# A change to a kernel

A Trainium2 kernel in raw Bass. Each change is traced through the code before it is run; then its result is given, and at the end why.

## The inputs

From the reference program:

~~~python
kernel_name = 'mk_perceiver_d2_seqx_r2_b63b6f'
~~~

The reference program's inputs, by name, type and shape:

~~~text
x: float32 [2, 128, 512]
ctx_1024: float32 [2, 2048, 512]
L0_xattn_Wq: float32 [512, 1024]
L0_xattn_bq: float32 [1024]
L0_xattn_Wk: float32 [512, 1024]
L0_xattn_bk: float32 [1024]
L0_xattn_Wv: float32 [512, 1024]
L0_xattn_bv: float32 [1024]
L0_xattn_Wo: float32 [1024, 512]
L0_xattn_bo: float32 [512]
L0_xattn_ln_gamma: float32 [512]
L0_xattn_ln_beta: float32 [512]
L0_attn_Wq: float32 [512, 512]
L0_attn_Wk: float32 [512, 512]
L0_attn_Wv: float32 [512, 512]
L0_attn_Wo: float32 [512, 512]
L0_attn_Wg: float32 [512, 512]
L0_attn_Wgk: float32 [512, 16]
L0_attn_Wb: float32 [512, 16]
L0_attn_bb: float32 [16]
L0_attn_A_log: float32 [16]
L0_attn_conv_q_w: float32 [512, 4]
L0_attn_conv_k_w: float32 [512, 4]
L0_attn_conv_v_w: float32 [512, 4]
L0_attn_gnorm_w: float32 [32]
L0_attn_dt_bias: float32 [16]
L0_ffn_gate_w: float32 [8, 512]
L0_ffn_w1: float32 [8, 2048, 512]
L0_ffn_w2: float32 [8, 512, 2048]
L0_ffn_w3: float32 [8, 2048, 512]
L1_xattn_Wq: float32 [512, 512]
L1_xattn_Wkv: float32 [64, 512]
L1_xattn_Wc: float32 [512, 512]
L1_attn_Wq: float32 [512, 512]
L1_attn_bq: float32 [512]
L1_attn_Wk: float32 [512, 512]
L1_attn_bk: float32 [512]
L1_attn_Wv: float32 [512, 512]
L1_attn_bv: float32 [512]
L1_attn_Wo: float32 [512, 512]
L1_attn_bo: float32 [512]
L1_ffn_w1_w: float32 [2048, 512]
L1_ffn_w1_s: float32 [2048]
L1_ffn_w2_w: float32 [2048, 512]
L1_ffn_w2_s: float32 [2048]
L1_ffn_h1_w: float32 [2048, 2048]
L1_ffn_h1_s: float32 [2048]
L1_ffn_h2_w: float32 [2048, 2048]
L1_ffn_h2_s: float32 [2048]
L1_ffn_w3_w: float32 [512, 2048]
L1_ffn_w3_s: float32 [512]
~~~

## The kernel

This version passes the check below. Parts that the changes do not touch are left out, as marked.

~~~python
from contextlib import ExitStack
import numpy as np
import concourse.bass as bass
from concourse import mybir
P = 128
B = 2
D = 512
C = D // P
T = B * P
CTX = 2048
KB = CTX // 512
KC = CTX // P
H = 16
PAIRS = H // 2
DK = D // H
TAPS = 4
E = 8
F = 2048
FQ = F // 512
# ... lines 20 to 25 left out
BLK_MOE = 5
BLK_X1 = BLK_MOE + E * FQ * 3
BLK_LIN = BLK_X1 + 2
# ... lines 29 to 38 left out
CONST_NAMES = ["ident", "le", "gt", "past", "fold", "upto", "after", "ropec", "ropes",
               "partner", "iota", "sums", "heads0", "heads1", "heads2", "heads3"]
CONST_WIDTH = {"after": DK}
CONST, NCONST = {}, 0
# ... lines 43 to 58 left out
def constants():
    r, c = np.indices((P, P))
    t = {"ident": r == c, "le": r <= c, "gt": r > c}
# ... lines 62 to 81 left out
def build(nc, x, ctxT, ctx_rows, wq, wk, wv, wo, stream, small, cols, rows, consts, out):
# ... lines 83 to 87 left out
    with ExitStack() as ctx:
        def sb(name, shape, dt=fp32):
            return ctx.enter_context(nc.sbuf_tensor(name, shape, dt))
# ... lines 91 to 95 left out
        cst = sb("cst", [P, NCONST])
# ... lines 97 to 112 left out
        psum = ctx.enter_context(nc.psum_tensor("psum", [P, 8, 512], fp32))
        def C_(name, w=P):
            return cst[:, CONST[name]:CONST[name] + w]
# ... lines 116 to 167 left out
        def need(pe, k, more_rounds=None):
            turn = 16 * (k // RING + 1)
            pe.wait_ge(blk_arrived[k % RING], turn if more_rounds is None else more_rounds * 16 + turn)
        def link(dve, ins, count=[0]):
            count[0] += 1
            ins.then_inc(v_chain, 1)
            dve.wait_ge(v_chain, count[0])
        def link_a(act, ins, count=[0]):
            count[0] += 1
            ins.then_inc(a_chain, 1)
            act.wait_ge(a_chain, count[0])
        def norm_stats_dve(dve, n):
            for b in range(B):
                ins = nc.vector.bn_stats(stats[:, b, :], x_res[:, b, :])
                if b == B - 1:
                    link(dve, ins)
            for b in range(B):
                nc.vector.bn_aggr(mv[:, b, :], stats[:, b, :]).then_inc(ln_var, 1)
            dve.wait_ge(ln_std, n + 1)
            link(dve, nc.vector.reciprocal(rstd[:, :], std[:, :]))
            for b in range(B):
                nc.vector.tensor_scalar(xn[:, b, :], x_res[:, b, :], mv[:, b, 0:1], rstd[:, b:b + 1],
                                        ALU.subtract, ALU.mult).then_inc(xn_ready, 1)
        def norm_dve(dve, n):
            norm_stats_dve(dve, n)
            norm_turned_dve(dve, n)
        def norm_turned_dve(dve, n):
            dve.wait_ge(xnT_filled, 2 * n + 1)
            nc.vector.tensor_copy(xnT[:, :, 0:P], psum[:, 0, :].rearrange("p (c t) -> p c t", c=C)).then_inc(xnT_v, 1)
        def norm_std_act(act, n):
            act.wait_ge(ln_var, 2 * n + 2)
            nc.scalar.activation(std[:, :], mv[:, :, 1], ACT.Sqrt, bias=epst[:, 0:1]).then_inc(ln_std, 1)
        def norm_act(act, n):
            norm_std_act(act, n)
            norm_turned_act(act, n)
# ... lines 203 to 209 stand in the diff
                    last = nc.tensor.transpose(psum[:, b, c * P:(c + 1) * P], xn[:, b, c * P:(c + 1) * P], C_("ident"))
                last.then_inc(xnT_filled, 1)
            pe.wait_ge(xnT_v, n + 1)
            pe.wait_ge(xnT_a, n + 1)
        PARTS = ((0, 0), (0, 1), (1, 0))
        def lo_part(out, v, hi):
            return nc.vector.tensor_tensor(out, v, hi.bitcast(fp32), ALU.subtract)
        ctxT_sb = [[view((b * KB + kb) * C * 512, C, 512) for kb in range(KB)] for b in range(B)]
        NU = B * PAIRS
        SLOTS = 12
        cx = [[view(i * C * CTX + kb * C * 512, C, 512, one_pass=True) for kb in range(KB)] for i in range(2)]
        cx_in = [view(C * CTX + kb * C * 512, C, 512) for kb in range(KB)]
        o = B * C * CTX
        kT = [view(o + i * CTX, CTX) for i in range(2)]
        o += 2 * CTX
        pT = [view(o + h * CTX, KC, P) for h in range(2)]
        o += 2 * CTX
        attnT = view(o, PAIRS, T)
        o += PAIRS * T
        wq_sb = view(o, C, P)
        o += C * P
        W3 = 3 * P // 2
        wk_sb = [view(o + i * C * W3, C, W3, one_pass=True) for i in range(2)]
        o += 2 * C * W3
        wk_in = view(o, C, W3)
        o += C * W3
# ... lines 236 to 294 left out
        def pv_bank(j):
            return 7 if j < NU - 1 else 4
        def project_k(pe, n, kb):
# ... lines 298 to 300 left out
            bank = psum[:, kv_bank(n, item), :]
            w = slice(0, P) if kb < KB // 2 else slice(P // 2, W3)
            for wp, xp in ((0, 0), (1, 0), (0, 1)):
# ... lines 304 to 307 left out
                for c in range(C):
# ... lines 309 to 312 left out
                    last = nc.tensor.matmul(bank, wk_sb[wp][:, c, w], cx[xp][kb][:, c, :],
# ... lines 314 to 319 left out
        def project_v(pe, g, parts=range(2)):
            m, i, n = g // 8, g % 8, g // 4
            item = f"v{g % 4}"
            bank = psum[:, kv_bank(n, item), :]
# ... lines 324 to 327 left out
            for q in parts:
                kc = 2 * i + q
                for wp, xp in ((0, 0), (1, 0), (0, 1)):
                    for c in range(C):
                        if c % 2 == 0:
                            pe.wait_ge(ctx_lo if xp else ctx_hi, ctx_count(m // 4, kc // 4, c // 2))
                        last = nc.tensor.matmul(bank[:, q * T:(q + 1) * T], cx[xp][kc // 4][:, c, kc % 4 * P:(kc % 4 + 1) * P],
# ... lines 335 to 346 left out
        def scores(pe, j, h):
            if 2 * j + h:
                pe.wait_ge(scores_out, 2 * (2 * j + h))
            if h == 0:
                pe.wait_ge(kv_evac, kv(j, "k3"))
                pe.wait_ge(q_ready, j + 1)
            for kc in range(KC // 2):
                for half in range(2):
                    a = 64 * (h if half == 0 else 1 - h)
                    k0 = (half * KC // 2 + kc) * P
                    last = nc.tensor.matmul(psum[:, 2 * half + kc // 4, kc % 4 * P:kc % 4 * P + P], kT[j % 2][a:a + 64, k0:k0 + P],
                                            qT[a:a + 64, j % 2, half, :], start=True, stop=True)
            last.then_inc(scores_ready, 1)
        def turn_max(pe, j, h):
            if h == 0 and j + 1 < NU:
                pe.wait_ge(q_ready, j + 2)
            pe.wait_ge(smax_ready, 2 * j + h + 1)
            nc.tensor.transpose(psum[:, SIDE_BANK, 3 * P:4 * P], tmax[:, 0:P], C_("ident")).then_inc(smax_moved, 1)
        def spread_max(pe, j, h):
            pe.wait_ge(mdiag_ready, 2 * j + h + 1)
            nc.tensor.matmul(psum[:, SPREAD_BANK, 0:P], ones[:, :], mdiag[:, :], start=True, stop=True).then_inc(smax_moved, 1)
        def mix_values(pe, j):
            m = j // 2
            pe.wait_ge(kv_evac, kv(2 * m + 1, "v3"))
            for kc in range(KC):
                if kc == 0 or kc == KC // 2:
                    pe.wait_ge(exp_ready, 4 * j + 3 + (kc > 0))
                for h in range(2):
# ... lines 375 to 380 stand in the diff
                                        start=True, stop=True)
            last.then_inc(pv_done, 1)
        def out_proj(pe, b, pairs):
            for hp in pairs:
                last = nc.tensor.matmul(psum[:, OUT_BANK[b], :], attnT[:, hp, b * P:(b + 1) * P],
                                        wo_sb[hp // 4][:, hp % 4, :], start=hp == 0, stop=hp == PAIRS - 1)
            return last
        def cross0_pe(pe):
            project_k(pe, 0, 0)
            project_v(pe, 0)
            project_v(pe, 1)
            project_k(pe, 0, 1)
            project_v(pe, 2)
            project_v(pe, 3)
            pe.wait_ge(x_loaded, 32)
            norm_pe(pe, 0)
            project_q(pe, 0)
            project_k(pe, 0, 2)
            project_k(pe, 0, 3)
            pe.wait_ge(cst_loaded, 16)
            for j in range(NU - 1):
                n = j + 1
                scores(pe, j, 0)
                project_k(pe, n, 0)
                scores(pe, j, 1)
                project_q(pe, n)
                project_v(pe, 4 * n, (0,))
# ... lines 408 to 418 left out
            j = NU - 1
            scores(pe, j, 0)
            pe.wait_ge(wo_arrived, 32)
            out_proj(pe, 0, range(0, 3))
            scores(pe, j, 1)
            out_proj(pe, 0, range(3, 5))
            pe.wait_ge(head_done, NU - 1)
# ... lines 426 to 429 left out
            pe.wait_ge(scores_out, 4 * NU)
# ... lines 431 to 436 left out
            pe.wait_ge(head_done, NU)
# ... lines 438 to 462 left out
        def spread_dve(dve, j, h):
            dve.wait_ge(smax_moved, 4 * j + 2 * h + 1)
            link(dve, nc.vector.reduce_max(smax[:, :], psum[:, SIDE_BANK, 3 * P:4 * P], AX.X))
            nc.vector.tensor_scalar(mdiag, C_("ident"), smax[:, 0:1], None, ALU.mult).then_inc(mdiag_ready, 1)
# ... lines 467 to 501 left out
        def cross0_dve(dve):
# ... lines 503 to 518 left out
            for j in range(NU):
# ... lines 520 to 523 left out
                if n < NU:
# ... lines 525 to 532 left out
                if n == NU:
# ... lines 534 to 544 left out
                if j % 2 == 0 and j < NU - 2:
# ... lines 546 to 549 left out
                if n + 1 < NU:
                    split_wk_dve(dve, n + 1)
            heads_dve(dve, NU - 1)
            dve.wait_ge(x0_filled, 2)
            out_norm_dve(dve, 1)
        def split_wk_act(act, n):
# ... lines 556 to 558 left out
            nc.scalar.copy(wk_sb[0], wk_in).then_inc(wk_hi, 1)
        def split_wv_act(act, m):
            act.wait_ge(wv_arrived, m * 16 + 16)
            nc.scalar.copy(wv_sb[0], wv_in[:, :, :]).then_inc(wv_hi, 1)
        def split_ctx_act(act, b, kb):
            act.wait_ge(ctx_arrived[kb], b * 16 + 16)
            nc.scalar.copy(cx[0][kb], cx_in[kb]).then_inc(ctx_hi, 1)
# ... lines 566 to 572 left out
        def evac_v_act(act, g):
            item = f"v{g % 4}"
            act.wait_ge(kv_filled, kv(g // 4, item))
            nc.scalar.copy(vslot(g), psum[:, kv_bank(g // 4, item), :].rearrange("p (q n) -> p q n", q=2)).then_inc(kv_evac, 1)
        def scores_act(act, j, h):
# ... lines 578 to 580 left out
            for i in range(2):
                nc.scalar.copy(pT[h][:, i * KC // 2:(i + 1) * KC // 2, :].rearrange("p q t -> p (q t)"),
# ... lines 583 to 588 left out
        def cross0_act(act):
            split_wk_act(act, 0)
            for i, c in enumerate(HALVES):
                act.wait_ge(ctx_half if i else ctx_arrived[0], 16)
                nc.scalar.copy(cx[0][0][:, c, :], cx_in[0][:, c, :]).then_inc(ctx_hi, 1)
# ... lines 594 to 609 left out
            for j in range(NU):
                n = j + 1
                scores_act(act, j, 0)
                if n < NU:
                    evac_k_act(act, n, 0)
                scores_act(act, j, 1)
                if n == NU:
# ... lines 617 to 629 left out
                if j % 2 == 0 and j < NU - 2:
# ... lines 631 to 638 left out
                if n + 1 < NU:
# ... lines 640 to 756 left out
        def bank4(i):
            return psum[:, i, :].rearrange("p (a t) -> p a t", a=4)
# ... lines 759 to 785 left out
        def project_mix(pe, m, cc, c):
            if cc == c == 0:
                need(pe, BLK_MIX + m)
# ... lines 789 to 794 left out
        def turn_mix(pe, m, bank):
            pe.wait_ge(mix_silu, m + 1)
            for i in range(2):
                last = nc.tensor.matmul(psum[:, bank + i, :], C_("partner"), yc_flat[:, m * W + i * 512:m * W + (i + 1) * 512],
                                        start=True, stop=True)
            last.then_inc(turn_filled, 1)
        def tile_products(bank):
            for g in range(G):
                for a in range(NT):
                    for i in range(4):
                        k = krot[tile_rows(i), g // B, g % B, tile_rows(a)]
                        o = g % 4 * P + a * DK
                        last = nc.tensor.matmul(psum[tile_rows(i), bank + g // 4, o:o + DK], k, k, start=True, stop=True)
# ... lines 808 to 815 left out
        def place(v, bank):
            for a in range(NT):
                for i in range(4):
                    last = nc.tensor.matmul(psum[tile_rows(i), bank, a * G:(a + 1) * G], C_("ident")[:, tile_rows(a)],
                                            v.rearrange("p (b c i) -> p i c b", b=B, i=4)[:, i, :, :], start=True, stop=True)
            return last
        def mixer_pe(pe):
# ... lines 823 to 833 left out
            for k in range(2):
                nc.tensor.matmul(psum[:, k, :], fold_r[0:DK, :], past_r[0:DK, 0:DK].unsqueeze(1).to_broadcast([DK, P // 8, DK]),
                                 start=True, stop=False)
                for g in range(4 * k, 4 * k + 4):
                    h = g % B * H + 4 * (g // B)
                    last = nc.tensor.matmul(psum[:, k, g % 4 * P:g % 4 * P + P], later_g[:, h:h + 4, :], C_("upto"),
# ... lines 840 to 861 left out
            for n in range(G):
# ... lines 863 to 865 left out
                nc.tensor.matmul(psum[:, n % 4, :], C_("gt"), four(gm, n), start=True, stop=False)
# ... lines 867 to 922 left out
            for b in range(B):
                for cc in range(C):
                    nc.tensor.matmul(psum[0:H, 4 * b + 1, 0:P], C_("sums")[:, (C + cc) * H:(C + cc + 1) * H], sq[:, 1, cc, b, :],
                                     start=cc == 0, stop=False)
                pe.wait_ge(osq_ready, b + 1)
                for cc in range(C):
                    last = nc.tensor.matmul(psum[0:H, 4 * b + 1, 0:P], C_("sums")[:, cc * H:(cc + 1) * H], osq[:, b, cc, :],
                                            start=False, stop=cc == C - 1)
                last.then_inc(ms_filled, 1)
            for b in range(B):
                pe.wait_ge(rs_ready, b + 1)
                for cc in range(C):
                    last = nc.tensor.matmul(psum[:, 4 * b + 1, cc * P:(cc + 1) * P], C_(f"heads{cc}")[0:H, :], rs[0:H, b * P:(b + 1) * P],
                                            start=True, stop=True)
                last.then_inc(bc_filled, 1)
            need(pe, BLK_MIX + 4)
# ... lines 939 to 944 left out
        def evac_mix_act(act, m, cc):
# ... lines 946 to 948 left out
            nc.scalar.copy(xpad[:, n, :, TAPS - 1:], v)
            nc.scalar.activation(yc[:, n, :, :], v, ACT.Identity,
                                 scale=K_("convw", (CONV_OF[m] * C + cc) * TAPS + TAPS - 1)).then_inc(mix_evac, 1)
        def silu_mix_act(act, m):
            act.wait_ge(conv, (TAPS - 1) * C * (m + 1))
            nc.scalar.activation(yc_flat[:, m * W:(m + 1) * W], yc_flat[:, m * W:(m + 1) * W], ACT.Silu).then_inc(mix_silu, 1)
        def square_mix_act(act, i, m):
            act.wait_ge(mix_silu, m + 1)
            nc.scalar.activation(sq[:, i, :, :, :], yc[:, C * m:C * (m + 1), :, :], ACT.Square).then_inc(sq_ready, 1)
        def mixer_act(act):
            norm_act(act, 1)
            nc.scalar.copy(fold_r[0:DK, :], C_("fold")[0:DK, :]).then_inc(past_ready, 1)
            nc.scalar.copy(past_r, C_("past")).then_inc(past_ready, 1)
            nc.scalar.copy(ident_r, C_("ident")).then_inc(past_ready, 1)
            act.wait_ge(mix_z, 2)
            nc.scalar.activation(ez[:, :, :], za[:, :, :], ACT.Exp, scale=-1.0).then_inc(mix_gates, 1)
            nc.scalar.activation(alog[:, :], R_("mix_alog"), ACT.Exp).then_inc(mix_gates, 1)
            act.wait_ge(mix_gates, 2)
            nc.scalar.activation(zl[:, :, :], ez[:, :, 0:H], ACT.Ln, bias=1.0).then_inc(mix_gates, 1)
            for cc in range(C):
                evac_mix_act(act, 0, cc)
            silu_mix_act(act, 0)
            square_mix_act(act, 0, 0)
            act.wait_ge(decd_filled, 1)
            nc.scalar.activation(decd, psum[:, 0:2, :].rearrange("p k (n r) -> p (k n) r", r=DK), ACT.Exp, scale=-1.0).then_inc(decd_exp, 1)
            act.wait_ge(ss_ready, 1)
            nc.scalar.activation(nk[:, :], sk[:, :], ACT.Sqrt).then_inc(nk_ready, 1)
            for h in range(BH):
                ins = nc.scalar.activation(gm[:, h, :], C_("le"), ACT.Identity, scale=by_head(gdec[:, :, :])[:, h:h + 1])
                if h % 4 == 3:
# ... lines 979 to 989 stand in the diff
            for i in range(2):
                wait_mix_chunk(act, 3, 2 * i + 1)
                nc.scalar.activation(gsT[:, 2 * i:2 * i + 2, :, :], psum[:, 6 + i, :].rearrange("p (c b t) -> p c b t", c=2, b=B),
                                     ACT.Silu).then_inc(mix_gs, 1)
            for b in range(B):
                act.wait_ge(qk_filled, b + 1)
                heads = qk[:, b * H:(b + 1) * H, :].rearrange("p (c i) t -> p i c t", i=4)
                for i in range(4):
                    nc.scalar.copy(heads[:, i, :, :], bank4(4 * b + i)).then_inc(qk_copied, 1)
            for b in range(B):
                act.wait_ge(o_filled, b + 1)
                nc.scalar.activation(osq[:, b, :, :], bank4(4 * b), ACT.Square).then_inc(osq_ready, 1)
            for b in range(B):
                act.wait_ge(ms_filled, b + 1)
                nc.scalar.activation(oroot[0:H, b * P:(b + 1) * P], psum[0:H, 4 * b + 1, 0:P], ACT.Sqrt, bias=epst[0:H, 2:3]).then_inc(ms_root, 1)
        def conv_mix_dve(dve, m, half):
            for n in range(2):
                dve.wait_ge(mix_evac, C * m + 2 * half + n + 1)
            first = (TAPS - 1) * 2 * (2 * m + half)
            for tap in range(TAPS - 1):
                for n in range(2):
                    cc = 2 * half + n
                    w = K_("convw", (CONV_OF[m] * C + cc) * TAPS + tap)
                    if tap:
                        dve.wait_ge(conv, first + 2 * (tap - 1) + n + 1)
                    y = yc[:, C * m + cc, :, :]
                    nc.vector.scalar_tensor_tensor(y, xpad[:, C * m + cc, :, tap:tap + P], w, y, ALU.mult, ALU.add).then_inc(conv, 1)
        def rope_start_dve(dve, m, rot):
            dve.wait_ge(mix_silu, m + 1)
            nc.vector.tensor_tensor(rot.rearrange("p c b t -> p (c b) t"), yc[:, C * m:C * (m + 1), :, :].rearrange("p c b t -> p (c b) t"),
                                    per_row(C_("ropec"), C * B), ALU.mult)
        def rope_dve(dve, n, rot, bank):
            dve.wait_ge(turn_filled, n + 1)
            link(dve, nc.vector.tensor_tensor(rturn, psum[:, bank:bank + 2, :].rearrange("p a (n t) -> p (a n) t", t=P),
                                              per_row(C_("ropes"), C * B), ALU.mult))
# ... lines 1025 to 1063 left out
        def mixer_dve(dve):
# ... lines 1065 to 1077 left out
            nc.vector.tensor_tensor(later_g, per_row(C_("after", DK), BH), per_elem(by_head(gdec[:, :, :]), DK), ALU.mult).then_inc(later_g_ready, 1)
# ... lines 1079 to 1125 left out
            for b in range(B):
# ... lines 1127 to 1129 left out
                nc.vector.scalar_tensor_tensor(t1[:, :, b, :], bank4(4 * b), gcol[:, 0:1], gsT[:, :, b, :], ALU.mult, ALU.mult)
# ... lines 1131 to 1133 left out
            for b in range(B):
                dve.wait_ge(bc_filled, b + 1)
                nc.vector.tensor_tensor(yT[:, :, b * P:(b + 1) * P], bank4(4 * b + 1), t1[:, :, b, :], ALU.mult).then_inc(y_ready, 1)
            nc.vector.tensor_scalar(slots[:, :], C_("iota"), 1 - FAR_SLOT, None, ALU.add)
# ... lines 1138 to 1176 left out
        acc_upd = sem("acc_upd")
        wcur_ready = sem("wcur_ready")
        overfull_known = sem("overfull_known")
        norm_hi = sem("norm_hi")
        norm_lo = sem("norm_lo")
        sel_ready = sem("sel_ready")
        xg_filled = sem("xg_filled")
        xg_ready = sem("xg_ready")
        selT_filled = sem("selT_filled")
        selT_ready = sem("selT_ready")
        moe_hi = sem("moe_hi")
        moe_lo = sem("moe_lo")
        moe_used = sem("moe_used")
        g_silu = silu_ready
        g_hid = hid_free
        hT_filled = up_filled
        hT_hi = wcur_ready
        hT_lo = sem("hT_lo")
        y_evac = sem("y_evac")
        scatter_filled = sem("scatter_filled")
        xg_lo = sem("xg_lo")
        moe_added = sem("moe_added")
        def experts_pe(pe):
            norm_pe(pe, 2)
            for b in range(B):
                for c in range(C):
# ... lines 1203 to 1208 stand in the diff
            nc.tensor.matmul(psum[:, 7, E:3 * E], every, chosen[:, 0:1, :].to_broadcast([P, 2, E]), start=True, stop=False)
            nc.tensor.matmul(psum[:, 7, 2 * E:3 * E], every, chosen[:, 1, :], start=False, stop=False)
            nc.tensor.matmul(psum[:, 7, 0:E], C_("le"), chosen[:, 0, :], start=False, stop=False)
            nc.tensor.matmul(psum[:, 7, E:2 * E], C_("le"), chosen[:, 1, :], start=False, stop=True).then_inc(gate_filled, 1)
            pe.wait_ge(norm_lo, 1)
            for g in range(2):
                pe.wait_ge(sel_ready, g + 1)
                for i, xp in enumerate(xn_parts):
                    for c in range(C):
                        if g:
                            pe.wait_ge(xg_lo if i else xg_ready, c + 1)
                        elif i == 1 and c == C - 1:
                            pe.wait_ge(overfull_known, 1)
                        for b in range(B):
                            last = nc.tensor.matmul(psum[:, 4 * i + c, :], xp[:, b, c * P:(c + 1) * P],
                                                    sel[:, b, 4 * g:4 * g + 4, :], start=b == 0, stop=b == 1)
                        last.then_inc(xg_filled, 1)
            pe.wait_ge(overfull_known, 1)
            most = pe.value_load(overfull[0:1, 0:1], min_val=0, max_val=T)
            with pe.If(most < P + 1):
                gathered_experts_pe(pe)
            with pe.Else():
                dense_experts_pe(pe)
        def up_ready(eng, e, u, i, f):
            if f < 3:
                eng.wait_ge(up_filled, e * (6 * FQ) + (6 * u + 3 * i + f + 1))
            else:
                eng.wait_ge(blk_used, e * NEXP + (BLK_MOE + MOE_POS[u, i] + 1))
        def dense_experts_pe(pe):
            with pe.Fori(0, E) as e:
                for q, (u, i) in enumerate(MOE_ORDER):
                    k = BLK_MOE + q
                    need(pe, k, e * (NEXP // RING))
# ... lines 1242 to 1257 left out
        def gathered_experts_pe(pe):
            def turn_sel(pe):
                pe.wait_ge(sel_ready, 3)
                for e in range(E):
                    if e == 4:
                        pe.wait_ge(selT_ready, 2)
                    for b in range(B):
                        o = (e % 2) * T + b * P
                        last = nc.tensor.transpose(psum[:, 6 + e // 2 % 2, o:o + P], selw[:, b, e, :], C_("ident"))
# ... lines 1267 to 1311 left out
            def turn_hid(pe, t):
# ... lines 1313 to 1315 left out
                for f in range(4):
                    last = nc.tensor.transpose(psum[:, 4, f * P:(f + 1) * P], hsb[t % 2][:, f * P:(f + 1) * P], C_("ident"))
# ... lines 1318 to 1332 left out
        def split_hi_moe(act, p):
# ... lines 1334 to 1337 left out
            nc.scalar.copy(mwhi[p % MB], ring[k % RING][:, :]).then_inc(moe_hi, 1)
# ... lines 1339 to 1344 left out
        def experts_act(act):
# ... lines 1346 to 1349 left out
            nc.scalar.copy(xn_parts[0], xn[:, :, :]).then_inc(norm_hi, 1)
            for g in range(2):
                for c in range(C):
                    act.wait_ge(xg_filled, 8 * g + c + 1)
                    nc.scalar.copy(xg[0][:, c, 4 * g:4 * g + 4, :], bank4(c)).then_inc(xg_ready, 1)
# ... lines 1355 to 1367 left out
        def gathered_experts_act(act):
            for e in range(E):
                for q, (u, i) in enumerate(MOE_ORDER):
# ... lines 1371 to 1376 left out
                    if e == 0 and q == 1:
                        for n in range(4):
                            act.wait_ge(selT_filled, n + 1)
                            nc.scalar.copy(selT[:, 2 * n:2 * n + 2, :],
                                           psum[:, 6 + n % 2, :].rearrange("p (e t) -> p e t", e=2)).then_inc(selT_ready, 1)
                    if q in MOE_TURN:
                        act.wait_ge(hT_filled, e * FQ + MOE_TURN[q] + 1)
                        nc.scalar.copy(hT[MOE_TURN[q]][0], bank4(4)).then_inc(hT_hi, 1)
                    if q == NEXP - 1:
                        act.wait_ge(moe_used, p + 1)
                        nc.scalar.copy(yexp[:, :], psum[:, 5, :]).then_inc(y_evac, 1)
                    if p + MB < E * NEXP:
                        split_hi_moe(act, p + MB)
        def gates_dve(dve):
# ... lines 1391 to 1430 left out
            for h in range(2):
                for c in range(C):
                    dve.wait_ge(xg_filled, 8 * h + C + c + 1)
                    nc.vector.tensor_copy(xg[1][:, c, 4 * h:4 * h + 4, :], bank4(4 + c)).then_inc(xg_lo, 1)
# ... lines 1435 to 1476 left out
        def gathered_experts_dve(dve):
            nc.vector.memset(wcur[:, :], 0.0).then_inc(blk_used, MB)
            flat = lambda v: v.rearrange("p b e s -> p (b e) s")
            dve.wait_ge(sel_ready, 2)
            dve.wait_ge(acc_upd, 1)
            nc.vector.tensor_tensor(flat(selw), flat(sel).bitcast(fp32), per_elem(gt["weight"][:, :, :].rearrange("p b e -> p (b e)"), P),
                                    ALU.mult).then_inc(sel_ready, 1)
            for e in range(E):
                for q, (u, i) in enumerate(MOE_ORDER):
                    p, t = e * NEXP + q, e * FQ + u
                    if i == 1:
                        dve.wait_ge(g_silu, t + 1)
                        dve.wait_ge(moe_used, p + 1)
                        nc.vector.tensor_tensor(hsb[t % 2], ssilu[t % 2], psum[:, 2 + t % 2, :], ALU.mult).then_inc(g_hid, 1)
                    if q in MOE_TURN:
                        v = MOE_TURN[q]
                        dve.wait_ge(hT_hi, e * FQ + v + 1)
                        nc.vector.tensor_tensor(hT[v][1], bank4(4), hT[v][0].bitcast(fp32), ALU.subtract).then_inc(hT_lo, 1)
                    if p + MB < E * NEXP:
                        split_lo_moe(dve, p + MB)
            dve.wait_ge(scatter_filled, E)
            nc.vector.tensor_tensor(x_res[:, :, :], x_res[:, :, :], psum[:, 6:8, :], ALU.add).then_inc(moe_added, 1)
        qpT = view(16384, C, T)
        mem = view(17408, B, D)
        memT = view(18432, C, T)
        mkz = view(19456, B, 4, P)
        la = view(20480, B, H, P)
        laT = view(24576, B, H, P)
# ... lines 1505 to 1510 stand in the diff
        nlm = sb("nlm", [P, B, H])
        ls = sb("ls", [P, B, H])
        ctx_back = [sem(f"ctx_back{b}") for b in range(B)]
        x1_proj = sem("x1_proj")
        qp_ready = sem("qp_ready")
        pick_scores = sem("pick_scores")
        top_found = sem("top_found")
        at_found = sem("at_found")
        picked = sem("picked")
        mem_arrived = [sem(f"mem_arrived{b}") for b in range(B)]
        memT_filled = sem("memT_filled")
        memT_ready = sem("memT_ready")
        mkv_filled = sem("mkv_filled")
        mkz_ready = sem("mkz_ready")
        mv_ready = sem("mv_ready")
        la_filled = sem("la_filled")
        lm_ready = sem("lm_ready")
        la_exp = sem("la_exp")
        la_ready = sem("la_ready")
        laT_filled = sem("laT_filled")
        laT_ready = sem("laT_ready")
        x1o_filled = sem("x1o_filled")
        x1o_ready = sem("x1o_ready")
        PICK_BANK = (4, 0)
        MEM_BANK, MK_BANK, MV_BANK = (4, 0), (6, 1), (7, 2)
        X1_BANK = (5, 6)
        LA_SCALE = float(1.0 / np.sqrt(DK).astype(np.float32))
        def cross1_pe(pe):
            norm_pe(pe, 3)
            need(pe, BLK_X1)
            for ec in range(C):
                for c in range(C):
                    last = nc.tensor.matmul(psum[:, 2 + ec // 2, (ec % 2) * T:(ec % 2) * T + T],
                                            block(BLK_X1)[:, c, ec * P:(ec + 1) * P], xnT[:, c, :],
                                            start=c == 0, stop=c == C - 1)
                if ec % 2:
                    last.then_inc(x1_proj if ec == 1 else blk_used, 1)
            pe.wait_ge(qp_ready, 2)
            def pick_part(b, parts):
                for n in parts:
                    kb, c = n // C, n % C
                    last = nc.tensor.matmul(psum[:, PICK_BANK[b] + kb, :], qpT[:, c, b * P:(b + 1) * P],
                                            ctxT_sb[b][kb][:, c, :], start=c == 0, stop=c == C - 1)
                return last
            def turn_mem(b):
                pe.wait_ge(mem_arrived[b], 16)
                for c in range(C):
                    last = nc.tensor.transpose(psum[:, MEM_BANK[b], c * P:(c + 1) * P], mem[:, b, c * P:(c + 1) * P], C_("ident"))
                last.then_inc(memT_filled, 1)
            def project_mem(b):
                pe.wait_ge(memT_ready, b + 1)
                for c in range(C):
                    last = nc.tensor.matmul(psum[:, MK_BANK[b], 0:P], S_("x1_k")[:, c, :], memT[:, c, b * P:(b + 1) * P],
                                            start=c == 0, stop=c == C - 1)
                last.then_inc(mkv_filled, 1)
                for c in range(C):
                    last = nc.tensor.matmul(psum[:, MV_BANK[b], 0:DK], memT[:, c, b * P:(b + 1) * P], S_("x1_v")[:, c, :],
                                            start=c == 0, stop=c == C - 1)
                last.then_inc(mkv_filled, 1)
            def logits(b):
                pe.wait_ge(mkz_ready, b + 1)
                pe.wait_ge(mv_ready, b + 1)
                for j in range(C):
                    nc.tensor.matmul(psum[:, PICK_BANK[b] + j, :], qpT[:, j, b * P:(b + 1) * P], mkz[:, b, :, :],
                                     start=True, stop=True).then_inc(la_filled, 1)
            def turn_la(b, j):
                pe.wait_ge(la_ready, C * b + j + 1)
                for i in range(4):
                    last = nc.tensor.transpose(psum[:, PICK_BANK[b] + j, i * P:(i + 1) * P], la[:, b, 4 * j + i, :], C_("ident"))
                last.then_inc(laT_filled, 1)
            def mix_mem(b, j, out):
                pe.wait_ge(laT_ready, C * b + j + 1)
                for i in range(4):
                    last = nc.tensor.matmul(out[DK * i:DK * i + DK, :], mvt[:, b, :], laT[:, b, 4 * j + i, :], start=True, stop=True)
                return last
            def out_x1(b, c):
# ... lines 1587 to 1600 stand in the diff
            for j in range(C):
                turn_la(0, j)
# ... lines 1603 to 1619 stand in the diff
        def cross1_act(act):
            norm_act(act, 3)
            for i in range(2):
                if i == 0:
                    act.wait_ge(x1_proj, 1)
                else:
                    act.wait_ge(blk_used, BLK_X1 + 1)
                nc.scalar.copy(qpT[:, 2 * i:2 * i + 2, :], psum[:, 2 + i, :].rearrange("p (c t) -> p c t", c=2)).then_inc(qp_ready, 1)
            def copy_mem(b):
                act.wait_ge(memT_filled, b + 1)
                nc.scalar.copy(memT[:, :, b * P:(b + 1) * P], bank4(MEM_BANK[b])).then_inc(memT_ready, 1)
            def copy_mv(b):
                act.wait_ge(mkv_filled, 2 * b + 2)
                nc.scalar.copy(mvt[:, b, :], psum[:, MV_BANK[b], 0:DK]).then_inc(mv_ready, 1)
            def exp_la(b, j):
                act.wait_ge(lm_ready, C * b + j + 1)
                for i in range(4):
                    h = 4 * j + i
                    ins = nc.scalar.activation(la[:, b, h, :], psum[:, PICK_BANK[b] + j, i * P:(i + 1) * P], ACT.Exp,
                                               bias=nlm[:, b, h:h + 1], scale=LA_SCALE, accum_out=ls[:, b, h:h + 1])
                ins.then_inc(la_exp, 1)
            copy_mem(0)
            copy_mv(0)
            exp_la(0, 0)
            exp_la(0, 1)
            copy_mem(1)
            exp_la(0, 2)
            copy_mv(1)
# ... lines 1648 to 1667 stand in the diff
                nc.vector.tensor_scalar(pick[b][:, :], at8[b][:, 0:1], b * CTX, None, ALU.add).then_inc(picked, 1)
            def spread_mk(b):
                dve.wait_ge(mkv_filled, 2 * b + 1)
                nc.vector.tensor_tensor(mkz[:, b, :, :], per_row(psum[:, MK_BANK[b], 0:P], 4),
                                        per_elem(K_("headmask", 0, 4), P), ALU.mult).then_inc(mkz_ready, 1)
            def largest_la(b, j):
                dve.wait_ge(la_filled, C * b + j + 1)
                heads = slice(4 * j, 4 * j + 4)
                link(dve, nc.vector.reduce_max(lm[:, b, heads], bank4(PICK_BANK[b] + j), AX.X))
                nc.vector.tensor_scalar(nlm[:, b, heads], lm[:, b, heads], -LA_SCALE, None, ALU.mult).then_inc(lm_ready, 1)
            def scale_la(b, j):
                dve.wait_ge(la_exp, C * b + j + 1)
                heads = slice(4 * j, 4 * j + 4)
                link(dve, nc.vector.reciprocal(ls[:, b, heads], ls[:, b, heads]))
                nc.vector.tensor_tensor(la[:, b, heads, :], la[:, b, heads, :], per_elem(ls[:, b, heads], P), ALU.mult).then_inc(la_ready, 1)
            def copy_laT(b, j):
                dve.wait_ge(laT_filled, C * b + j + 1)
                nc.vector.tensor_copy(laT[:, b, 4 * j:4 * j + 4, :], bank4(PICK_BANK[b] + j)).then_inc(laT_ready, 1)
            pick_dve(0)
            spread_mk(0)
            pick_dve(1)
            for j in range(C):
                largest_la(0, j)
            scale_la(0, 0)
            spread_mk(1)
            scale_la(0, 1)
            largest_la(1, 0)
            largest_la(1, 1)
            scale_la(0, 2)
            largest_la(1, 2)
            largest_la(1, 3)
            scale_la(0, 3)
            for j in range(C):
                copy_laT(0, j)
# ... lines 1702 to 1712 stand in the diff
            link(dve, nc.vector.tensor_tensor(x_res[:, 1, :], x_res[:, 1, :], psum[:, X1_BANK[1], :], ALU.add))
        lz = view(0, 3, C, T)
        le = view(3 * C * T, 2, C, T)
        lqk = view(5 * C * T, 2, C, T)
        lkv = view(7 * C * T, C * B, P)
        lden = view(8 * C * T, C * B, P)
        lvT = view(9 * C * T, C, T)
        ly = view(10 * C * T, B, D)
        lkvs = sb("lkvs", [P, C * B])
        lks = sb("lks", [P, C * B])
        LIN_Q_BANK = (2, 3, 4, 5)
        lin_filled = sem("lin_filled")
        lmin_ready = sem("lmin_ready")
        lexp_ready = sem("lexp_ready")
        lv_ready = sem("lv_ready")
        ly_ready = sem("ly_ready")
        lgelu = sem("lgelu")
        def linear_pe(pe):
            norm_pe(pe, 4)
            for m in range(3):
                need(pe, BLK_LIN + m)
                for cc in range(C):
                    out = psum[:, LIN_Q_BANK[cc], 0:T] if m == 2 else psum[:, 4 + 2 * m + cc // 2, (cc % 2) * T:(cc % 2) * T + T]
                    if m == 2 and cc == 2:
                        pe.wait_ge(lexp_ready, 1)
                    for c in range(C):
# ... lines 1739 to 1741 left out
            need(pe, BLK_LIN + 3)
# ... lines 1743 to 1826 left out
        fsilu = view(o, 4, T)
        o += 4 * T
        fhid = view(o, 4, T)
        o += 4 * T
        fy = view(o, B, D)
        NFFN = NBLK - BLK_W12
        w_hi = sem("w_hi")
        w_lo = sem("w_lo")
        ffn_filled = sem("ffn_filled")
        ffn_act = sem("ffn_act")
        ffn_hi = sem("ffn_hi")
        ffn_lo = sem("ffn_lo")
        def split_hi(act, j, reg=None):
            k = BLK_W12 + j
            if reg is None:
                act.wait_ge(blk_arrived[k % RING], 16 * (k // RING + 1))
                if j >= 2:
                    act.wait_ge(blk_used, k - 1)
            else:
                act.wait_ge(blk_arrived[k % RING], reg * 16 + 16 * (k // RING + 1))
                act.wait_ge(blk_used, reg * RING + (k - 1))
            nc.scalar.copy(whi[j % 2], ring[k % RING][:, :]).then_inc(w_hi, 1)
        def split_lo(dve, j, reg=None):
            dve.wait_ge(w_hi, j + 1 if reg is None else reg * RING + (j + 1))
            nc.vector.tensor_tensor(wlo[j % 2], ring[(BLK_W12 + j) % RING][:, :], whi[j % 2].bitcast(fp32),
                                    ALU.subtract).then_inc(w_lo, 1)
        def parts_ready(pe, j, reg=None):
# ... lines 1854 to 1864 stand in the diff
                j, f = n // 2, n % 4
                if n % 2 == 0:
                    parts_ready(pe, j)
                    w = [v[j % 2].rearrange("p (c i n) -> p c i n", c=C, i=2) for v in (whi, wlo)]
                if n >= 4:
                    pe.wait_ge(ffn_lo, n - 3)
                for i in range(2):
                    for c in range(C):
                        for wp, xp in PARTS:
                            last = nc.tensor.matmul(psum[:, f, i * T:(i + 1) * T], w[wp][:, c, i, (n % 2) * P:(n % 2 + 1) * P],
                                                    fxT[xp][:, c, :], start=c == wp == xp == 0, stop=c == C - 1 and wp == 1)
                last.then_inc(blk_used if n % 2 else ffn_filled, 1)
            for layer, src in enumerate((heven, hodd)):
                j0 = FC // 2 + layer * FC
                with pe.Fori(0, FC // RING) as it:
                    for s in range(RING):
                        j = j0 + s
                        parts_ready(pe, j, it)
                        w = [v[j % 2].rearrange("p (c n) -> p c n", c=FC) for v in (whi, wlo)]
                        pe.wait_ge(ffn_act, it * RING + (FC * (layer + 1) + s - 3))
                        for c in range(FC):
                            if c == 0:
                                pe.wait_ge(ffn_lo, FC * (layer + 1) - 1)
                            if c == FC - 1:
                                pe.wait_ge(ffn_lo, FC * (layer + 1))
                            for wp, xp in PARTS:
                                last = nc.tensor.matmul(psum[:, 4 + s, 0:T], w[wp][:, c, :], src[xp][:, c, :],
# ... lines 1892 to 1906 left out
        def ffn_scalar(act):
            norm_std_act(act, 5)
            split_hi(act, 1)
            for b in range(B):
                act.wait_ge(xnT_filled, 2 * 5 + b + 1)
                nc.scalar.copy(fxT[0][:, :, b * P:(b + 1) * P], psum[:, b, :].rearrange("p (c t) -> p c t", c=C)).then_inc(norm_hi, 1)
# ... lines 1913 to 1918 left out
            for layer, (dst, name) in enumerate(((hodd, "h1_s"), (heven, "h2_s"))):
                j0, done = FC // 2 + layer * FC, FC * (layer + 1)
                with act.Fori(0, FC // RING) as it:
                    for s in range(RING):
# ... lines 1923 to 1928 left out
                        nc.scalar.copy(dst[0][:, ds(it * RING + s, 1), :], fhid[:, s:s + 1, :]).then_inc(ffn_hi, 1)
# ... lines 1930 to 1963 left out
        def _(sp):
# ... lines 1965 to 1984 left out
            sp.dma_start(C_("ident"), consts[:, 0:P]).then_inc(x_loaded, 16)
# ... lines 1986 to 1992 left out
            sp.dma_start(cst[:, P:], consts[:, P:]).then_inc(cst_loaded, 16)
# ... lines 1994 to 1997 left out
            for j in range(NU - 1):
                n = j + 1
                if n + 1 < NU:
# ... lines 2001 to 2010 left out
                if n == NU - 1:
# ... lines 2012 to 2015 left out
                if n + 1 < NU:
# ... lines 2017 to 2023 left out
            sp.wait_ge(kv_filled, kv(NU - 1, "v3"))
            dma_block(sp, MIX_ORDER[0], BLK_MIX)
            sp.wait_ge(pv_done, NU - 2)
            dma_block(sp, MIX_ORDER[2], BLK_MIX + 2)
            sp.wait_ge(pv_done, NU)
# ... lines 2029 to 2035 left out
            turns = (NBLK - BLK_X1) // RING
            with sp.Fori(0, turns) as i:
                for s in range(RING):
                    dma_block(sp, ds(i * RING + (BLK_X1 + s), 1), BLK_X1 + s, used=i * RING + (BLK_X1 + s - RING + 1))
            for k in range(BLK_X1 + turns * RING, NBLK):
# ... lines 2041 to 2045 left out
        def _(gp):
# ... lines 2047 to 2049 left out
            for b in range(B):
                for kb in range(KB):
                    if b == 0 and kb < 2:
                        gp.wait_ge(blk_used, BLK_X1 - 8 + 4 * kb)
# ... lines 2054 to 2061 left out
        def _(act):
# ... lines 2063 to 2069 left out
        def _(dve):
# ... lines 2071 to 2077 left out
        def _(pe):
# ... lines 2079 to 2143 left out
~~~

## The check

Each version is built for the chip and then run in the instruction-level simulator with its race detector on. The run must end, and the outputs must be finite and agree with the reference within bounds. A version can fail by a data race, a semaphore race, a deadlock, NaN or inf, wrong values, a read of memory that it has not written, or a refusal by the build. The simulator fills memory that was never written with NaN and refuses most reads of bytes that still belong to an earlier tile. The race detector takes semaphore waits and drains, with what follows from them, as order. Queue order serves between TensorE's matmuls and transposes, except in the row-tile case below; on another engine it does not order a compute instruction's write after an earlier compute instruction's read, whatever the distance. It also counts as data races, when nothing orders them, two engines on one PSUM bank and 32-partition quadrant, reads included; two matmuls from different row tiles of one tiling mode into one bank and quadrant; and two Pool instructions in which different Q7 cores both read or both write the same 16 partitions, the cores being counted from each operand's start partition. A wait on an engine's compute instruction covers its earlier compute instructions. Most reads of SBUF or PSUM bytes last written under another tensor's name are refused, padding included.

## Change 1, to the kernel above

~~~diff
--- before.py
+++ after.py
@@ -203,7 +203,13 @@
         def norm_turned_act(act, n):
             act.wait_ge(xnT_filled, 2 * n + 2)
             nc.scalar.copy(xnT[:, :, P:T], psum[:, 1, :].rearrange("p (c t) -> p c t", c=C)).then_inc(xnT_a, 1)
+        def keep_clock(pe, bank, n):
+            for _ in range(n):
+                nc.tensor.matmul(psum[:, bank, 0:T], C_("ident"), cst[:, 0:T], start=True, stop=True)
+        NORM_WAIT = {1: (12, 2), 2: (7, 3), 3: (7, 2), 4: (7, 5)}
         def norm_pe(pe, n):
+            if n in NORM_WAIT:
+                keep_clock(pe, NORM_WAIT[n][1], NORM_WAIT[n][0])
             for b in range(B):
                 pe.wait_ge(xn_ready, 2 * n + b + 1)
                 for c in range(C):
@@ -375,6 +381,8 @@
                     a = j % 2 * P + 64 * h
                     nc.tensor.matmul(psum[64 * h:64 * h + 64, pv_bank(j), 0:P], vslot(8 * m + kc // 2)[:, kc % 2, a:a + 64],
                                      pT[h][:, kc, :], start=kc == 0, stop=kc == KC - 1)
+            if j == NU - 1:
+                keep_clock(pe, 2, 10)
             pe.wait_ge(sum_ready, 2 * j + 2)
             for h in range(2):
                 last = nc.tensor.matmul(psum[64 * h:64 * h + 64, pv_bank(j), P:2 * P], ones[:, 0:64], tsum[h],
@@ -979,11 +987,11 @@
                     ins.then_inc(gm_ready, 1)
             for cc in range(C):
                 evac_mix_act(act, 1, cc)
-            silu_mix_act(act, 1)
-            square_mix_act(act, 1, 1)
             for n in range(G):
                 act.wait_ge(dec_filled, n + 1)
                 nc.scalar.activation(four(dec, n), bank4(n % 4), ACT.Exp, scale=-1.0).then_inc(dec_exp, 1)
+            silu_mix_act(act, 1)
+            square_mix_act(act, 1, 1)
             for cc in range(C):
                 evac_mix_act(act, 2, cc)
             silu_mix_act(act, 2)
@@ -1203,6 +1211,7 @@
                     last = nc.tensor.matmul(psum[:, 6, b * E:(b + 1) * E], xnT[:, c, b * P:(b + 1) * P],
                                             S_("gate")[:, c, :], start=c == 0, stop=c == C - 1)
             last.then_inc(gate_filled, 1)
+            keep_clock(pe, 3, 5)
             pe.wait_ge(gdist_ready, 1)
             chosen = gt["rest"]
             every = C_("le")[:, P - 1:P].to_broadcast([P, P])
@@ -1505,6 +1514,7 @@
         x1oT = view(28672, C, T)
         mvt = sb("mvt", [P, B, DK])
         top8 = [sb(f"top8_{b}", [P, 8]) for b in range(B)]
+        top16 = [sb(f"top16_{b}", [P, 16]) for b in range(B)]
         at8 = [sb(f"at8_{b}", [P, 8], u32) for b in range(B)]
         pick = [sb(f"pick{b}", [P, 1], u32) for b in range(B)]
         lm = sb("lm", [P, B, H])
@@ -1587,14 +1597,18 @@
                 return nc.tensor.matmul(psum[:, X1_BANK[b], :], x1oT[:, c, b * P:(b + 1) * P], block(BLK_X1 + 1)[:, c, :],
                                         start=c == 0, stop=c == C - 1)
             pe.wait_ge(ctx_back[0], KB * 16)
-            pick_part(0, range(16)).then_inc(pick_scores, 1)
+            pick_part(0, range(0, 12)).then_inc(pick_scores, 1)
+            pick_part(0, range(12, 16)).then_inc(pick_scores, 1)
             pe.wait_ge(ctx_back[1], KB * 16)
-            pick_part(1, range(0, 10))
+            pick_part(1, range(0, 8))
             turn_mem(0)
-            pick_part(1, range(10, 12))
+            pick_part(1, range(8, 10))
             project_mem(0)
+            pick_part(1, range(10, 12)).then_inc(pick_scores, 1)
             pick_part(1, range(12, 16)).then_inc(pick_scores, 1)
             logits(0)
+            pe.wait_ge(at_found, 2)
+            keep_clock(pe, 3, 7)
             turn_mem(1)
             project_mem(1)
             logits(1)
@@ -1603,17 +1617,20 @@
             for j in range(C):
                 last = mix_mem(0, j, psum[:, PICK_BANK[0], j * P:(j + 1) * P])
             last.then_inc(x1o_filled, 1)
+            need(pe, BLK_X1 + 1)
             turn_la(1, 0)
-            need(pe, BLK_X1 + 1)
             pe.wait_ge(x1o_ready, 1)
-            for c in range(C):
-                last = out_x1(0, c)
-            last.then_inc(x1_proj, 1)
+            out_x1(0, 0)
             for j in range(1, C):
                 turn_la(1, j)
+                last = out_x1(0, j)
+                if j == C - 1:
+                    last.then_inc(x1_proj, 1)
                 mix_mem(1, j - 1, psum[:, PICK_BANK[1] + j - 1, 0:P]).then_inc(x1o_filled, 1)
+            pe.wait_ge(x1o_ready, 2)
+            out_x1(1, 0)
             mix_mem(1, C - 1, psum[:, PICK_BANK[1] + C - 1, 0:P]).then_inc(x1o_filled, 1)
-            for c in range(C):
+            for c in range(1, C):
                 pe.wait_ge(x1o_ready, c + 2)
                 last = out_x1(1, c)
             last.then_inc(blk_used, 1)
@@ -1648,20 +1665,28 @@
             exp_la(0, 3)
             for j in range(C):
                 exp_la(1, j)
-            for j in range(C - 1):
+            def copy_laT(j):
+                act.wait_ge(laT_filled, C + j + 1)
+                nc.scalar.copy(laT[:, 1, 4 * j:4 * j + 4, :], bank4(PICK_BANK[1] + j)).then_inc(laT_ready, 1)
+            def copy_x1o(j):
                 act.wait_ge(x1o_filled, j + 2)
                 nc.scalar.copy(x1oT[:, j, P:T], psum[:, PICK_BANK[1] + j, 0:P]).then_inc(x1o_ready, 1)
-                if j == C - 3:
-                    act.wait_ge(laT_filled, 2 * C)
-                    nc.scalar.copy(laT[:, 1, 4 * (C - 1):, :], bank4(PICK_BANK[1] + C - 1)).then_inc(laT_ready, 1)
-            act.wait_ge(x1o_filled, C + 1)
-            nc.scalar.copy(x1oT[:, C - 1, P:T], psum[:, PICK_BANK[1] + C - 1, 0:P]).then_inc(x1o_ready, 1)
+            copy_laT(0)
+            copy_laT(1)
+            for j in range(C - 2):
+                copy_x1o(j)
+                copy_laT(j + 2)
+            copy_x1o(C - 2)
+            copy_x1o(C - 1)
         def cross1_dve(dve):
             norm_dve(dve, 3)
             def pick_dve(b):
-                dve.wait_ge(pick_scores, b + 1)
                 scores = psum[:, PICK_BANK[b]:PICK_BANK[b] + 4, :].rearrange("p a n -> p (a n)")
-                nc.vector.max(top8[b][:, :], scores).then_inc(top_found, 1)
+                dve.wait_ge(pick_scores, 2 * b + 1)
+                nc.vector.max(top16[b][:, 0:8], scores[:, 0:1536])
+                dve.wait_ge(pick_scores, 2 * b + 2)
+                link(dve, nc.vector.max(top16[b][:, 8:16], scores[:, 1536:]))
+                nc.vector.max(top8[b][:, :], top16[b][:, :]).then_inc(top_found, 1)
                 dve.wait_ge(top_found, b + 1)
                 nc.vector.max_index(at8[b][:, :], top8[b][:, :], scores).then_inc(at_found, 1)
                 dve.wait_ge(at_found, b + 1)
@@ -1702,11 +1727,8 @@
             scale_la(1, 0)
             dve.wait_ge(x1o_filled, 1)
             nc.vector.tensor_copy(x1oT[:, :, 0:P], bank4(PICK_BANK[0])).then_inc(x1o_ready, 1)
-            copy_laT(1, 0)
             for j in range(1, C):
                 scale_la(1, j)
-                if j < C - 1:
-                    copy_laT(1, j)
             dve.wait_ge(x1_proj, 2)
             nc.vector.tensor_tensor(x_res[:, 0, :], x_res[:, 0, :], psum[:, X1_BANK[0], :], ALU.add)
             dve.wait_ge(blk_used, BLK_X1 + 2)
@@ -1854,11 +1876,13 @@
             pe.wait_ge(w_hi, j + 1 if reg is None else reg * RING + (j + 1))
             pe.wait_ge(w_lo, j + 1 if reg is None else reg * RING + (j + 1))
         def ffn_pe(pe):
+            keep_clock(pe, 6, 13)
             for b in range(B):
                 pe.wait_ge(xn_ready, 2 * 5 + b + 1)
                 for c in range(C):
                     last = nc.tensor.transpose(psum[:, b, c * P:(c + 1) * P], xn[:, b, c * P:(c + 1) * P], C_("ident"))
                 last.then_inc(xnT_filled, 1)
+            keep_clock(pe, 6, 4)
             pe.wait_ge(norm_hi, B + 1)
             pe.wait_ge(norm_lo, B + 1)
             for n in range(FC):
~~~

### Trace

1. The hunks, in order.
- `keep_clock` writes `psum[:, bank, 0:T]` from `C_("ident")` and `cst[:, 0:T]`. `norm_pe` calls it before its waits: n=1 bank 2, n=2 bank 3, n=3 bank 2, n=4 bank 5.
- `mix_values` at j = NU-1 = 15 adds 10 matmuls to bank 2.
- `mixer_act` moves the second silu and square after the G decay exps.
- `experts_pe` adds 5 matmuls to bank 3.
- `top16` is new, [P,16] per batch.
- `cross1_pe` splits the pick into 12+4 parts, so `pick_scores` counts two per batch. It adds a wait on `at_found` 2 and 7 matmuls to bank 3, and it interleaves `turn_la`, `out_x1` and `mix_mem`.
- `cross1_act` takes over the four laT copies of b=1; `cross1_dve` drops them and runs three maxes per batch.
- `ffn_pe` adds 13 and 4 matmuls to bank 6.

2. Is the operand of `keep_clock` legal and written? ident and the columns after it come from two DMAs into `cst`. The PE waits `x_loaded` 32 and `cst_loaded` 16 in `cross0_pe` before the j loop, and every call comes later. The output is 256 fp32, 1 KiB, inside one bank, with K=M=128. `start=True` clears bits of that bank and the matmul overwrites columns 0:256, so any open group in the bank or live result in those columns is at stake; the bank users decide.

3. `mix_values`, j=15, bank 2. `scores(pe, 15, h)` writes banks 0 to 3. The loop has waited `exp_ready` 4*15+3 = 63 and then 64 before the clock matmuls. pv_bank(15) is 4, so the value results there are not overwritten. The code that reads the scores before the exps is partly left out, as is the increment of `exp_ready`. Norm 1 follows in bank 2 after `scores_out` 4*NU; readers in between are in left-out lines.

4. `mixer_act` order. Counts are unchanged: `mix_silu` still gets 2 from m=1, `sq_ready` its second. The question is whether the PE needs `turn_mix(pe, 1, ...)` before it produces `dec_filled`. The visible decay loop has only the `gt` matmul, and its neighbours are left out, so no cycle can be shown. `gm` has no dependence on the second silu.

5. Norm 2 and 3, experts. Banks 3 and 2 are written before `xn_ready` is waited. The last readers of those banks in the mixer and the expert branches are largely left out; no claim follows.

6. The pick. For b=0, n=0..11 gives kb 0..2, banks 4 to 6, then `pick_scores` 1. n=12..15 is bank 7, then 2. DVE waits 2b+1 = 1 and reads columns 0:1536, exactly three banks; it waits 2 before 1536:2048. Bank 7 is still being filled during the first max, a different bank. For b=1, parts 0..7, 8..9 and 10..11 fill banks 0 to 2, giving `pick_scores` 3, and the last four give 4. The DVE waits 3 and 4. Nobody else is shown waiting on that semaphore.

7. `top16` bytes. The first max writes 0:8 without a link, the second writes 8:16 and is linked. The wait on the second covers the earlier one, so the third max reads finished bytes. The eight largest of the two sets of eight are the eight largest of all 2048, so `max_index` still finds its value. The growth is 128 bytes per partition.

8. `pe.wait_ge(at_found, 2)` before bank 3. `pick_dve(1)` reads banks 0 to 3 and increments `at_found` to 2 on its `max_index`. Can that deadlock? `pick_dve(1)` needs `pick_scores` 4 and, before it, `spread_mk(0)` needs `mkv_filled` 1; both are issued earlier on the PE. `logits(0)` needs `mkz_ready` 1 and `mv_ready` 1, also available. Bank 3 is free at that point, and `logits(1)` rewrites it later in PE order.

9. The laT move. `laT_ready` 1 to 4 come from DVE for b=0. ACT waits `laT_filled` 5 first, and `turn_la(1, 0)` follows `mix_mem(0, 3)`, which waited `laT_ready` 4. So increments from the two engines are ordered. `x1o_ready` 1 comes from DVE; the PE waits it before `x1o_filled` can reach 2, which closes the same question there.

10. Progress by hand. PE: turn(1,0); out(0,0); j=1: turn(1,1), out(0,1), mix(1,0) needing `laT_ready` 5. ACT: laT 0, laT 1, x1o 0 at `x1o_filled` 2, laT 2 at `laT_filled` 7, which PE issues at j=2. It continues x1o 1, laT 3 at 8 (j=3), x1o 2, x1o 3. After j=3 the PE waits `x1o_ready` 2, met by x1o 0; then mix(1,3) needs `laT_ready` 8. `scale_la(1, j)` on DVE needs only `la_exp`. No cycle arises.

11. Accumulation: out(0,·) accumulates in bank 5 while turn and mix for b=1 use banks 0 to 3. out(1,0) opens bank 6. No group is cleared by another.

12. Norm 4, bank 5. `X1_BANK = (5, 6)`, so bank 5 holds the b=0 projection. Its reader is DVE: `dve.wait_ge(x1_proj, 2)` then `tensor_tensor(x_res[:, 0, :], ..., psum[:, X1_BANK[0], :], ALU.add)`. Which wait puts the PE after that read? After out(0,3) raises `x1_proj` to 2, the PE waits `laT_ready` 7, `x1o_ready` 2, `laT_ready` 8, then `x1o_ready` 3, 4, 5. Those come from ACT copies. Their DVE ancestor is `la_ready` 8 from `scale_la(1, 3)`, which stands before the add and says nothing about it. Then out(1,3) increments `blk_used`, `cross1_pe` ends, and `linear_pe` opens with `norm_pe(pe, 4)`, whose first act is 7 matmuls into bank 5.

13. Could something later order it? The add carries no increment. The link is on the following add of `x_res[:, 1, :]`, which waits `blk_used` BLK_X1+2, and the PE meets DVE progress only at `xn_ready` 9, after the clock matmuls. Previously that wait preceded every PE write of bank 5. The Trainium skill, page "PSUM — Partial Sum Buffer", says TensorE writing and VectorE reading one bank and quadrant together collide. The written columns 0:256 also overlap the bytes read. The top-level PE body is left out, but the printed functions supply no wait.

14. `ffn_pe` bank 6: the last readers in `linear_pe`'s phase are left out. The second call, 4 matmuls, is after the transposes into banks 0 and 1, untouched by bank 6.

15. Weighing. The reordering of cross attention and the split max close. The bank 5 clock matmuls at norm 4 are unordered with DVE's read of the projection, on every schedule as far as order goes; wrong sums would be only a timing-dependent result of the same fault. The forecast is a data race on PSUM bank 5.

Verdict before the run: it fails with a data race (chance of passing: 7 in 100).

### Result

The version failed with a data race.

~~~text
PsumBankConflict: PSUM bank conflict (core 0): PE WRITE(psum) and the earlier DVE READ(psum) both use PSUM bank 5, partitions 0-31, and nothing orders them: the earlier instruction is DVE instruction #968 and engine PE is only synchronized with DVE instructions through #967.
Prior Instruction I-4246 : DVE TensorTensor wait:S[x1_proj]>=2 out=[dt.float32@x_res_set:[[1024, 128], [1, 512]]] in=[dt.float32@x_res_set:[[1024, 128], [1, 512]], dt.float32@psum_set+2560:[[4096, 128], [1, 512]]] op=AluOpType.add 
Current Instruction I-12622 :  PE Matmult out=[dt.float32@psum_set+2560:[[4096, 128], [1, 256]]] in=[dt.float32@cst_set:[[1952, 128], [1, 256]], dt.float32@cst_set:[[1952, 128], [1, 128]]] start_tensor_calc=True stop_tensor_calc=True tile_size=(128, 128) tile_position=(0, 0) 
~~~

## Trying a fix

Steps 12 and 13 found this: Matmult I-12622 is the clock matmul from `NORM_WAIT[4] = (7, 5)`, and DVE #968 is the add waiting `x1_proj` 2. The repair needs a bank whose readers precede the PE's last waits; bank 3's last reader is covered by `x1o_ready` 5.

~~~diff
--- before.py
+++ after.py
@@ -207,5 +207,5 @@
             for _ in range(n):
                 nc.tensor.matmul(psum[:, bank, 0:T], C_("ident"), cst[:, 0:T], start=True, stop=True)
-        NORM_WAIT = {1: (12, 2), 2: (7, 3), 3: (7, 2), 4: (7, 5)}
+        NORM_WAIT = {1: (12, 2), 2: (7, 3), 3: (7, 2), 4: (7, 3)}
         def norm_pe(pe, n):
             if n in NORM_WAIT:
~~~

Bank 3's last reader is the ACT copy `copy_x1o(C - 1)`, the fifth `x1o_ready` increment, and the PE waits for 5 before `out_x1(1, 3)`. Earlier pick, softmax and laT reads precede it through `at_found`, `la_ready` and `laT_ready`. No result in bank 3 is still needed, and no count changes. The remaining risk is bank 6 in `ffn_pe`: its last readers in the linear phase are left out, and the first fault may have hidden a like race. Chance of passing: 82 in 100.

The patched version passed the check.

The run confirms that bank 3 is free at norm 4 and that the `ffn_pe` clock matmuls in bank 6, left open by the forecast, raise no objection from the check; the patched version was not run on a chip. The patch cures the fault: the clock matmuls no longer touch the projection. It keeps all seven, adds no wait and gives up no overlap.

## Why change 1 failed

The rule that decides the case is in the Trainium skill's PSUM page: a TensorE write and a VectorE read of one bank and quadrant need order between them. Before the change, the PE's wait on `xn_ready` 9 came ahead of every later write to the projection's bank and covered DVE's read. The hazard is real on a chip, where a matmul landing first would replace columns 0:256, though timing may hide it.

The trace in hindsight. The forecast was right. Step 12 decided it by following the PE's waits after `x1_proj` 2 and finding ACT copies behind them; step 13 placed `xn_ready` 9 too late. Step 1 is false in "takes over the four laT copies of b=1": ACT already made the last one, so three move from DVE. The counts in steps 6, 8, 9, 10 and 12 recount correctly. Steps 3, 4, 5 and 14 leaned on left-out lines; the patched version passes with those same clock matmuls and the moved silu, so the check has no objection there. Step 13 left the top-level PE body open, and the message settles that no wait there orders the pair.

To carry over. When filler matmuls are placed ahead of a phase's first wait, find the last reader of their PSUM bank on every other engine and a PE wait that covers that very read; a wait met by a different engine's copies does not cover it unless its chain includes the read.
